# A change to a kernel

A Trainium2 kernel in raw Bass. Each change is traced through the code before it is run; then its result is given, and at the end why.

## The inputs

From the reference program:

~~~python
kernel_name = 'mk_conv_attn_hybrid_d2_conv_nchw384_r2_b14d8f'
~~~

The reference program's inputs, by name, type and shape:

~~~text
x: float32 [4, 192, 32, 32]
L0_conv_x_proj_weight: float32 [4, 38, 192]
L0_conv_dt_projs_weight: float32 [4, 192, 6]
L0_conv_dt_projs_bias: float32 [4, 192]
L0_conv_A_logs: float32 [768, 16]
L0_conv_Ds: float32 [768]
L0_conv_ln_weight: float32 [192]
L0_conv_ln_bias: float32 [192]
L1_attn_qkv_w: float32 [576, 192]
L1_attn_qkv_b: float32 [576]
L1_attn_proj_w: float32 [192, 192]
L1_attn_proj_b: float32 [192]
L1_attn_bias_table: float32 [19, 12]
L1_ffn_gate_w: float32 [192, 4]
L1_ffn_gate_b: float32 [4]
L1_ffn_w1: float32 [4, 192, 768]
L1_ffn_b1: float32 [4, 768]
L1_ffn_w2: float32 [4, 768, 192]
L1_ffn_b2: float32 [4, 192]
~~~

## The kernel

This version passes the check below. Parts that the changes do not touch are left out, as marked.

~~~python
from contextlib import ExitStack
import concourse.bass as bass
from concourse import mybir
F32 = mybir.dt.float32
BF16 = mybir.dt.bfloat16
ALU = mybir.AluOpType
ACT = mybir.ActivationFunctionType
AX = mybir.AxisListType
NB = 4
D = 192
HC = 96
HH = WW = 32
L = HH * WW
CH = 512
K = 4
N = 16
R = 6
GN_CH = 6
DD = 8
BLK = 32
NBLK = HC // BLK
SUB = BLK // DD
TILES = HC // DD
UNITS = 2 * K
HEADS = 12
DH = 16
QPART = 3
# ... lines 28 to 30 left out
START = 1
COL_DTB, COL_DS, COL_LNW, COL_LNB, COL_Q, COL_K, COL_PB = 0, 8, 16, 18, 20, 22, 24
NCOL = 26
class Own:
    def __init__(self, eng, sem):
        self.eng, self.sem, self.n = eng, sem, 0
    def __call__(self, ins):
        ins.then_inc(self.sem, 1)
        self.n += 1
        return ins
    def wait(self):
        self.eng.wait_ge(self.sem, self.n)
def prepare(nc, w, s):
# ... lines 44 to 51 stand in the diff
        wdt_rows = sb("wdt_rows", [HC, 2 * K, R])
        group = sb("group", [HC, HC])
        stats = sb("stats", [HC, 2 * NB, 2, 6])
# ... lines 55 to 58 left out
        shift = sb("shift_x", [HC, 2 * NB])
# ... lines 60 to 68 left out
        with nc.Block() as block:
            @block.sync
            def _(sp):
                for b in range(NB):
                    sp.dma_start(s.X[:, b, :, :], w.x[b].rearrange("(f p) h w -> p f (h w)", p=HC)).then_inc(x_in[b], 16)
# ... lines 74 to 96 left out
            def _(pool):
                pool.memset(s.eps5[:], 1e-5).then_inc(gp, 1)
                own = 1
# ... lines 100 to 105 left out
                step(pool.affine_select(out=s.ident[:], in_=s.ident[:], compare_op=ALU.not_equal, fill=1.0,
                                        base=0, pattern=[[-1, 128]], channel_multiplier=1))
# ... lines 108 to 110 left out
                step(pool.affine_select(out=g3, in_=g3, compare_op=ALU.is_ge, fill=0.0, base=0,
                                        pattern=[[-GN_CH, HC // GN_CH], [0, GN_CH]], channel_multiplier=1))
                pool.affine_select(out=g3, in_=g3, compare_op=ALU.is_ge, fill=0.0, base=GN_CH - 1,
                                   pattern=[[GN_CH, HC // GN_CH], [0, GN_CH]], channel_multiplier=-1).then_inc(masks, 1)
                pool.memset(s.average[:], 1.0 / D)
                step(pool.memset(s.ident_bf[:], 0.0))
                step(pool.affine_select(out=s.ident_bf[:], in_=s.ident_bf[:], compare_op=ALU.not_equal, fill=1.0,
                                        base=0, pattern=[[-1, 128]], channel_multiplier=1))
                step(pool.memset(s.sum_sel[:], 0.0))
                sel = s.sum_sel[:].rearrange("p (h c) -> p h c", c=32)
                step(pool.affine_select(out=sel, in_=sel, compare_op=ALU.not_equal, fill=1.0, base=-DH,
                                        pattern=[[-32, 4], [0, 32]], channel_multiplier=1))
                step(pool.memset(s.spread_sel[:], 0.0))
                v = s.spread_sel[:].rearrange("p s (d n) -> p s d n", d=DD)
                for part in range(QPART):
                    step(pool.affine_select(out=v, in_=v, compare_op=ALU.not_equal, fill=1.0, base=-BLK * part,
                                            pattern=[[-DD, SUB], [-1, DD], [0, N]], channel_multiplier=1))
                step(pool.memset(s.state_sel[:], 1.0))
                step(pool.affine_select(out=s.state_sel[:], in_=s.state_sel[:], compare_op=ALU.is_ge, fill=0.0, base=0,
# ... lines 130 to 136 stand in the diff
                pe.wait_ge(rows_in, 6 * 16)
                pe.transpose(ps[0:HC, 0, 0:NCOL], rows[:], s.ident[0:NCOL, 0:NCOL]).then_inc(pe_small, 1)
                pe.wait_ge(a_in, 16)
                pe.transpose(ps[:, 0, 32:32 + HC], a_rows[:], s.ident[0:HC, 0:HC]).then_inc(pe_small, 1)
# ... lines 141 to 160 left out
            def _(v):
                own = Own(v, dve)
# ... lines 163 to 190 left out
                own.wait()
                v.sem_inc(shift_ready, 1)
# ... lines 193 to 197 left out
                own.wait()
                for k in range(K):
                    for f in range(2):
# ... lines 201 to 203 left out
                        own(v.tensor_copy(s.w_xd[:, k % 2, f, 64 + BLK * r:64 + BLK * r + 2 * N], row[:, R:R + 2 * N]))
                v.wait_ge(aexp, 1)
                own(v.tensor_scalar(s.a_neg[:], a_exp[:], -1.0, None, ALU.mult))
                own.wait()
                own(v.tensor_reduce(s.d_sum[:], s.cols[:, COL_DS:COL_DS + 8].rearrange("p (k f) -> p f k", f=2),
                                    AX.X, ALU.add))
                own.wait()
                v.wait_ge(gp, 3)
                for f in range(2):
# ... lines 213 to 225 stand in the diff
        xd = sb("xd", [128, 2, L])
        dt = sb("dt", [HC, L])
        soft = sb("soft", [HC, L])
        dtu = sb("dtu", [HC, L])
        parts = sb("parts", [HC, QPART, L], BF16)
        stack = sb("stack", [HC, 2, NBLK, L], BF16)
        decay = sb("decay", [128, DR, L])
        rep = sb("rep", [128, L])
        hs = sb("hs", [128, HR, L])
        psU = ctx.enter_context(nc.psum_tensor("psU", [128, UR, CH], F32))
        psY = ctx.enter_context(nc.psum_tensor("psY", [128, 2, CH], F32))
        psP = ctx.enter_context(nc.psum_tensor("psP", [128, 2, CH], F32))
        landed = [sem(f"landed{i}") for i in range(DR)]
# ... lines 239 to 244 left out
        scan_done = sem("scan_done")
        hc_ready = sem("hc_ready")
# ... lines 247 to 250 left out
        exp_own, log_ready = sem("exp_own"), sem("log_ready")
        dt_ready, dt_stored = sem("dt_ready"), sem("dt_stored")
        dtu_ready, dtu_stored = sem("dtu_ready"), sem("dtu_stored")
# ... lines 254 to 259 stand in the diff
        def order(ui):
            f, p, r = ui // 4, ui // 2 % 2, ui % 2
            return f, p, r, p + 2 * r
        def rows_of(t):
            return BLK * (t % NBLK) + DD * (t // NBLK)
# ... lines 265 to 276 stand in the diff
                pe.sem_inc(scan_done, S0)
                pe.sem_inc(summed, SUM0 - 2)
                for first in (y_taken, hc_ready):
                    pe.sem_inc(first, START)
                def inputs(out, nb, p, c):
                    for h in range(2):
                        m = pe.matmul(out, s.w_xd[:, p, h, :], turned(s.X[:, nb, h, :], p)[:, 16 * c:16 * c + 16, :],
                                      start=(h == 0), stop=(h == 1))
                    m.then_inc(xd_proj, 1)
                def steps(nu, c):
                    f, p, r, k = order(nu)
                    pe.matmul(psP[0:HC, c, :], s.w_dt[BLK * r:BLK * r + R, p, HC * f:HC * f + HC],
                              xd[BLK * r:BLK * r + R, p, CH * c:CH * c + CH], start=True, stop=True).then_inc(z_proj, 1)
                def remainder(c, known, ready):
# ... lines 291 to 294 left out
                    m.then_inc(ready, 1)
                def skip(b, f, c):
                    pe.matmul(psY[0:HC, c, :], s.d_diag[:, f, :], s.X[:, b, f, CH * c:CH * c + CH], start=True, stop=False)
                def sum_states(n, ui, trip, c):
                    p = order(ui)[1]
                    if c == 0:
                        pe.wait_ge(hc_ready, n * TILES + (TILES + 3 * trip + 3 + START))
# ... lines 302 to 315 left out
                pe.wait_ge(dtu_ready, 1)
                pe.wait_ge(hi_ready, 1)
                for c in range(2):
                    remainder(c, 1, rest_ready)
                for c in range(2):
                    pe.wait_ge(mid_ready, c + 1)
                    remainder(c, 2, tail_ready)
# ... lines 323 to 330 stand in the diff
                        f, p, r, k = order(ui)
                        nb, nu = unit_ahead(b, ui)
                        pe.wait_ge(stacked[ui % 2], in_stack(b, ui))
                        for t in range(TILES):
                            gg, j = t // NBLK, t % NBLK
                            for c in range(2):
                                q = 2 * t + c
                                g = n * (2 * TILES) + q
                                pos = c if r == 0 else 1 - c
                                if t not in POOL_TILES:
                                    pe.wait_ge(scan_done, g + (S0 - UR + 1))
                                    pe.matmul(psU[:, q % UR, :], s.spread_sel[:, gg, :],
                                              stack[:, ui % 2, j, CH * pos:CH * pos + CH],
# ... lines 344 to 350 stand in the diff
                                        if ui in XD_UNITS:
                                            pe.wait_ge(xd_ready, b * 4 + (2 * XD_UNITS[ui] + 6))
                                        pe.wait_ge(dtu_ready, n + 2)
                                        pe.wait_ge(hi_ready, n + 2)
                                    remainder(c, 1, rest_ready)
                                if t == 7:
                                    pe.wait_ge(mid_ready, n * 2 + (c + 3))
                                    remainder(c, 2, tail_ready)
                                if t == 9:
                                    if c == 0:
                                        pe.wait_ge(xd_ready, nb * 4 + (2 * order(nu)[1] + 2))
                                    pe.wait_ge(lo_ready, n * 2 + (c + 3))
                                    steps(nu, c)
                                if t % 3 == 0:
                                    if t == 6 and ui % 4 == 0:
                                        if c == 0:
                                            pe.wait_ge(y_taken, b * 2 + (ui // 4 + 1 + START))
# ... lines 368 to 376 left out
            def _(act):
# ... lines 378 to 389 left out
                def part(i, n1, c, rest, ready):
# ... lines 391 to 413 left out
                with act.Fori(0, NB, 1) as b:
                    for ui in range(UNITS):
                        n = b * UNITS + ui
                        f, p, r, k = order(ui)
                        nb, nu = unit_ahead(b, ui)
                        for t in range(TILES):
                            col = k * (D // DD) + TILES * f + rows_of(t) // DD
                            to = at = decay[:, t % DR, :]
                            if t in POOL_TILES:
                                to = psU[:, 2 * t % UR:2 * t % UR + 2, :]
# ... lines 424 to 426 left out
                                act.wait_ge(scan_done, n * (2 * TILES) + (2 * t - 2 + S0))
                            act.wait_ge(landed[t % DR], n * (16 * TILES // DR) + (16 * (t // DR) + 16))
                            nc.scalar.activation(to, at, ACT.Exp,
                                                 scale=s.a_neg[:, col:col + 1]).then_inc(decay_ready, 1)
                            if t == 2 and ui in XD_UNITS:
# ... lines 432 to 439 stand in the diff
                                take(b if ui else (b + (NB - 1)) % NB, 1 - f, n * SUB)
                            if t == 6:
                                for c in range(2):
                                    part(1, n + 1, c, rest_ready, mid_ready)
                            if t == 8:
                                for c in range(2):
                                    part(2, n + 1, c, tail_ready, lo_ready)
                            if t == 10:
                                act.wait_ge(dtu_ready, n + 2)
# ... lines 449 to 455 left out
            def _(pool):
                pool.memset(hs[:], 0.0).then_inc(hc_ready, TILES)
                with pool.Fori(0, NB, 1) as b:
                    for ui in range(UNITS):
                        n = b * UNITS + ui
                        f, p, r, k = order(ui)
                        slot = 2 * p + r
                        nb, nu = unit_ahead(b, ui)
                        nf, np_ = order(nu)[0:2]
                        pool.wait_ge(bc_landed[slot], b * 32 + 32)
                        for t in range(TILES):
# ... lines 467 to 469 left out
                            pool.tensor_tensor(h, h, bc[:, slot, 1, :], ALU.mult).then_inc(hc_ready, 1)
                            if t + 3 in POOL_TILES:
                                i = POOL_TILES.index(t + 3)
                                pool.wait_ge(rep_landed, n * (16 * len(POOL_TILES)) + (16 * i + 16))
                                pool.tensor_tensor(rep[:], rep[:], bc[:, slot, 0, :], ALU.mult).then_inc(rep_ready, 1)
# ... lines 475 to 477 left out
                            if t == 11:
                                pool.wait_ge(tail_ready, n * 2 + 4)
                                pool.wait_ge(dtu_stored, n * 32 + 64)
                                pool.wait_ge(dt_ready, n + 3)
# ... lines 482 to 488 stand in the diff
                    f, p, r, k = order(ui)
                    t = q // 2
# ... lines 491 to 498 left out
                    v.tensor_tensor(u, u, bc[:, 2 * p + r, 0, CH * pos:CH * pos + CH], ALU.mult).then_inc(dbu_ready, 1)
                for n1 in range(2):
# ... lines 501 to 506 left out
                    v.tensor_tensor(dtu[:], dt[:], s.X[:, 0, 0, :], ALU.mult).then_inc(dtu_ready, 1)
                with v.Fori(0, NB, 1) as b:
                    for ui in range(UNITS):
# ... lines 510 to 512 left out
                        for q in range(2 * TILES):
# ... lines 514 to 539 left out
                            v.tensor_tensor_scan(h, da, du, init, ALU.mult, ALU.add).then_inc(scan_done, 1)
            @block.sync
            def _(sp):
                def keep_dt(slot):
                    sp.dma_start(s.dt_dram[slot], dt[:]).then_inc(dt_stored, 16)
                def keep_dtu(slot):
                    first = rows_of(POOL_TILES[0])
                    step = rows_of(POOL_TILES[1]) - first
                    src = dtu[first:first + DD, :]
                    sp.dma_start(s.dtu_dram[slot, 0], src).then_inc(dtu_stored, 16)
                    sp.dma_start(s.dtu_dram[slot, 1], dtu[first + step:first + step + DD, :]).then_inc(dtu_stored, 16)
                def keep_xd(p):
                    sp.dma_start(s.bc_dram[p], xd[64:128, p, :]).then_inc(xd_stored, 16)
                def load_dt(slot, t):
                    d = rows_of(t)
                    src = s.dt_dram[slot, d:d + DD, :].unsqueeze(1).broadcast_to([DD, N, L])
                    sp.dma_start(decay[:, t % DR, :], src).then_inc(landed[t % DR], 16)
# ... lines 557 to 572 stand in the diff
                sp.wait_ge(xd_stored, 32)
                load_bc(0)
                sp.wait_ge(dt_ready, 1)
                keep_dt(0)
                sp.wait_ge(dtu_ready, 1)
                keep_dtu(0)
                sp.wait_ge(dt_stored, 16)
                for t in range(DR):
# ... lines 581 to 589 stand in the diff
                    for ui in range(UNITS):
                        n = b * UNITS + ui
                        sp.wait_ge(dt_ready, n + 2)
                        keep_dt((ui + 1) % 4)
                        for t in range(TILES):
                            if t == TILES - DR:
                                sp.wait_ge(dt_stored, n * 16 + 32)
                                sp.sem_inc(rows_kept, 1)
                            sp.wait_ge(scan_done, n * (2 * TILES) + (2 * t + 2 + S0))
                            if t + DR < TILES:
                                load_dt(ui % 4, t + DR)
                            else:
                                load_dt((ui + 1) % 4, t + DR - TILES)
                            if t == POOL_TILES[0]:
                                load_rep(ui % 2, 1)
                            if t == 1:
                                sp.wait_ge(dtu_ready, n + 2)
# ... lines 607 to 625 stand in the diff
                            if t == POOL_TILES[1]:
                                sp.wait_ge(dtu_stored, n * 32 + 64)
                                load_rep((ui + 1) % 2, 0)
                for i in range(DR):
# ... lines 630 to 636 stand in the diff
    with ExitStack() as ctx:
        def sb(name, shape, dt=F32):
            return ctx.enter_context(nc.sbuf_tensor(tag + name, shape, dt))
        def sem(name):
            return ctx.enter_context(nc.semaphore(tag + name))
# ... lines 642 to 644 left out
        ps_mean = ctx.enter_context(nc.psum_tensor(tag + "ps_mean", [HC, 2, CH], F32))
# ... lines 646 to 651 left out
        def part(t, i, f):
            return t[:, i // 2, f, CH * (i % 2):CH * (i % 2) + CH]
        more = after(ctx, sb, sem, normed) if after else {}
# ... lines 655 to 733 left out
        cleared = sem("cleared")
# ... lines 735 to 756 left out
def qkv(nc, w, s):
    with ExitStack() as ctx:
        def sb(name, shape, dt=F32):
            return ctx.enter_context(nc.sbuf_tensor(name, shape, dt))
        def sem(name):
            return ctx.enter_context(nc.semaphore(name))
# ... lines 763 to 768 left out
        SLOTS = 3
        val = sb("val", [HC, SLOTS, L])
        rest = sb("qrest", [HC, SLOTS, L])
# ... lines 772 to 777 stand in the diff
        ps_v = ctx.enter_context(nc.psum_tensor("ps_v", [128, VRING, CH], F32))
        ps_mean = ctx.enter_context(nc.psum_tensor("ps_mean", [HC, CH], F32))
        ps_var = ctx.enter_context(nc.psum_tensor("ps_var", [HC, CH], F32))
# ... lines 781 to 784 left out
            sem("w_in"), sem("vb_in"), sem("p_in"), sem("tab_ext"), sem("tab_in"), sem("last_in"))
        pool_ready, w_turned, w_taken, q_proj, q_taken, v_proj, v_taken = (
# ... lines 787 to 792 stand in the diff
        squared, log_ready, dev_ready = sem("squared"), sem("log_ready"), sem("dev_ready")
        stored = [sem(f"stored{i}") for i in range(SLOTS)]
# ... lines 795 to 797 left out
        def norm_step(i, first, second):
# ... lines 799 to 801 left out
        with nc.Block() as block:
            @block.sync
            def _(sp):
                sp.dma_start(w_rows[:], w.qkvw.rearrange("(m p) d -> p m d", p=HC)).then_inc(w_in, 16)
                sp.dma_start(vb[:], w.qkvb[2 * D:3 * D].rearrange("(o d) -> o d", o=1).broadcast_to([128, D])).then_inc(vb_in, 16)
# ... lines 807 to 809 left out
                sp.dma_start(last_row[:], w.table[18:19, :].broadcast_to([19, HEADS])).then_inc(last_in, 16)
                sp.wait_ge(tab_ext, 32)
                win = bass.AP(s.ext[:, :].tensor, 0, [[HEADS, 19], [1, 19 * HEADS]])
                sp.dma_start(hankel[:].rearrange("p e h -> p (e h)"), win).then_inc(tab_in, 16)
                for i in range(NQ):
                    b, qk, f = i // 4, i // 2 % 2, i % 2
                    sp.wait_ge(lo_ready, i + 1)
# ... lines 817 to 824 stand in the diff
                    if c >= 2:
                        pool.wait_ge(mean_ready, c - 1)
# ... lines 827 to 831 left out
                    pool.tensor_tensor(q[:, 0, :], q[:, 0, :], q[:, 1, :], ALU.add).then_inc(sq_ready, 1)
                for stage in (add_halves, add_squares):
# ... lines 834 to 848 stand in the diff
                def mean(c):
                    pe.wait_ge(both_ready, c + 1)
                    if c:
# ... lines 852 to 892 left out
                for g in range(3):
                    for f in range(2):
                        t = pe.transpose(ps_w[:, g, HC * f:HC * f + HC],
# ... lines 896 to 902 stand in the diff
                def square(c):
                    act.wait_ge(centred, c + 1)
# ... lines 905 to 940 left out
            def _(v):
# ... lines 942 to 964 left out
                for i in range(NQ + 1):
                    if i < NQ:
# ... lines 967 to 973 left out
                        v.wait_ge(hi_ready, i + 1)
                        if i >= SLOTS:
                            v.wait_ge(mid_ready, i - SLOTS + 1)
                        v.tensor_tensor(rest[:, i % SLOTS, :], val[:, i % SLOTS, :], parts[:, i % SLOTS, 0, :],
                                        ALU.subtract).then_inc(rest_ready, 1)
                    if i:
                        v.wait_ge(mid_ready, i)
                        v.tensor_tensor(parts[:, (i - 1) % SLOTS, 2, :], rest[:, (i - 1) % SLOTS, :],
                                        parts[:, (i - 1) % SLOTS, 1, :],
                                        ALU.subtract).then_inc(lo_ready, 1)
                v.wait_ge(p_in, 16)
                v.wait_ge(pool_ready, 1)
                for f in range(2):
                    v.tensor_copy(p_pad[:, f, :, :, 0:DH].rearrange("p g j c -> p (g j) c"),
                                  p_rows[:, f, :].rearrange("p (g c) -> p g c", c=DH))
                    t = v.tensor_copy(p_pad[:, f, 0, 0, DH:DH + 1], s.cols[:, COL_PB + f:COL_PB + f + 1])
# ... lines 990 to 1001 stand in the diff
        def sb(name, shape, dt=F32):
            return ctx.enter_context(nc.sbuf_tensor(name, shape, dt))
        def sem(name):
            return ctx.enter_context(nc.semaphore(name))
        Q_PARTS, K_PARTS = [0, 0, 1, 1, 0, 2], [0, 1, 0, 1, 2, 0]
        KQ = DH * len(Q_PARTS)
        KM = KQ + QPART
        NHG = 3
        GH = 4
        KT = L // 128
        HALF = 2 * NHG * KT
        MAXES = GH * KT * 2
# ... lines 1014 to 1021 left out
        P = sb("P", [128, 2, GH, CH])
        v_now = sb("v_now", [128, KT, HEADS, 32])
# ... lines 1024 to 1026 left out
        R = 3
        ps1 = ctx.enter_context(nc.psum_tensor("ps1", [128, R, CH], F32))
        ps2 = ctx.enter_context(nc.psum_tensor("ps2", [128, R, CH], F32))
        assert NHG * MAXES % R == 0 and HALF * GH % R == 0
        psO = ctx.enter_context(nc.psum_tensor("psO", [128, CH], F32))
# ... lines 1032 to 1037 left out
        exp_done = sem("exp_done")
        pv_done = sem("pv_done")
        o_taken = sem("o_taken")
        misc_ready = sem("misc_ready")
        misc_taken = sem("misc_taken")
        own = sem("own_at")
# ... lines 1044 to 1064 left out
        with nc.Block() as block:
# ... lines 1066 to 1098 left out
            def _(sp):
# ... lines 1100 to 1115 left out
                with sp.Fori(0, NB, 1) as b:
                    for hg in range(NHG):
                        sp.wait_ge(misc_taken, b * MISC + (3 * hg + 2))
                        maxima(b * NHG + (hg + 1), (hg + 1) % NHG)
                        sp.wait_ge(s2_ready, (b * HALF + (hg + 1) * 2 * KT) * GH)
# ... lines 1121 to 1124 left out
            def _(pe):
                pe.sem_inc(max_done, R - 1)
                pe.sem_inc(exp_done, R)
                pe.sem_inc(pv_done, 1 + START)
                pe.sem_inc(on_ready, 1 + START)
                pe.sem_inc(o_taken, START)
                def first_scores(u, i, hg):
                    head, qt, c = u // (2 * KT), u // 2 % KT, u % 2
                    pe.wait_ge(max_done, i * MAXES + u)
                    corner = qt == 0 and c == 1
                    bank = (hg * MAXES + u) % R
# ... lines 1136 to 1142 stand in the diff
                    pe.wait_ge(exp_done, sl * GH + (head + 1))
                    bank = (((2 * hg + qc) * KT + kt) * GH + head) % R
                    corner = qc == 0 and kt == KT - 1
# ... lines 1146 to 1166 stand in the diff
                                 s.ident_bf[:]).then_inc(misc_ready, 1)
                def spread_sums(use, half, hb):
                    pe.wait_ge(o_taken, half + 1 + START)
                    pe.wait_ge(misc_taken, use)
                    pe.matmul(psM[:, :], s.sum_sel[:], o_raw[:, hb, :], start=True, stop=True).then_inc(misc_ready, 1)
                def project(b, x):
                    c, f = x // 2, x % 2
                    pe.wait_ge(misc_taken, b * MISC + (1 + PROJ[x]))
                    pe.wait_ge(on_ready, b * (2 * NHG) + (2 * NHG + c) + START)
# ... lines 1176 to 1186 left out
                def half_of(b, hg, qc, before):
                    half = b * (2 * NHG) + (2 * hg + qc)
                    nb, nhg, ni = step_ahead(b, hg, 1 + qc)
                    if qc == 0:
                        pe.wait_ge(nm_in, (b * NHG + (hg + 1)) * 16)
                        pe.wait_ge(v_set, b * NHG + (hg + 1))
                    else:
                        pe.wait_ge(stack_in[nhg], (nb + 1) * (2 * len(Q_PARTS) * 16))
                    for kt in range(KT):
                        sl = half * KT + kt
                        if kt:
                            late = (sl - 1, hg, kt - 1, half)
                        else:
                            late = (sl - 1, before[1], KT - 1, half - 1) if before else None
                        for x in range(GH):
# ... lines 1202 to 1209 stand in the diff
                            else:
                                spread_sums(before[0] * MISC + (1 + LAST_SUMS), half - 1, 1)
                        if kt == 1 and qc == 1:
                            pe.wait_ge(nmp_ready, b * NHG + (hg + 2))
                            turn_maxima(b * MISC + (1 + 3 * hg))
                        if kt >= 6 and hg == NHG - 1 and qc == 1:
                            project(b, kt - 6)
                        if kt >= 6 and hg == 0 and qc == 0 and before:
                            project(before[0], kt - 4)
                def halves(b, later):
                    for d, hg, qc in later:
                        half_of(b + d if d else b, hg, qc, (b, NHG - 1) if d else (b, hg - (1 - qc)))
                half_of(0, 0, 0, None)
                with pe.Fori(0, NB - 1, 1) as b:
# ... lines 1224 to 1231 stand in the diff
            @block.scalar
            def _(act):
                def read_sums(half, qc):
                    act.wait_ge(pv_done, half * KT + (KT + 1) + START)
                    act.wait_ge(on_ready, half + START)
                    nc.scalar.copy(o_raw[:, qc, :], psO[:, :]).then_inc(o_taken, 1)
                def log_sums(use, half):
                    act.wait_ge(misc_ready, use + 1)
                    act.wait_ge(on_ready, half + 1 + START)
# ... lines 1241 to 1245 left out
                def half_of(b, hg, qc, before):
                    half = b * (2 * NHG) + (2 * hg + qc)
# ... lines 1248 to 1250 left out
                    for kt in range(KT):
                        sl = half * KT + kt
                        act.wait_ge(pv_done, sl + START)
                        for head in range(GH):
                            act.wait_ge(s2_ready, sl * GH + (head + 1))
                            bank = (((2 * hg + qc) * KT + kt) * GH + head) % R
# ... lines 1257 to 1270 left out
                half = NB * 2 * NHG - 1
# ... lines 1272 to 1275 left out
            def _(v):
# ... lines 1277 to 1299 left out
                def half_of(b, hg, qc, before):
                    half = b * (2 * NHG) + (2 * hg + qc)
                    nb, nhg, ni = step_ahead(b, hg, 1 + qc)
# ... lines 1303 to 1328 left out
        cleared = sem("cleared")
# ... lines 1330 to 1349 left out
def experts(nc, w, s):
    with ExitStack() as ctx:
        def sb(name, shape, dt=F32):
            return ctx.enter_context(nc.sbuf_tensor(name, shape, dt))
        def sem(name):
            return ctx.enter_context(nc.semaphore(name))
# ... lines 1356 to 1371 left out
        b1_turned, logits, logits_taken, logits_turned, own, gates_ready = (
            sem("b1_turned"), sem("logits"), sem("logits_taken"), sem("logits_turned"), sem("own_ex"),
            sem("gates_ready"))
# ... lines 1375 to 1380 left out
        turned = sem("turned")
        summed = sem("res_ready")
        stored = [sem(f"res_out{c}") for c in range(2)]
# ... lines 1384 to 1526 left out
def program(nc, ins, out):
# ... lines 1528 to 1531 left out
    with ExitStack() as ctx:
        def sb(name, shape, dt=F32):
            return ctx.enter_context(nc.sbuf_tensor(name, shape, dt))
        s = Views()
        s.Y = sb("Y", [HC, NB, 2, L])
        s.cols = sb("cols", [HC, NCOL])
        s.ident = sb("ident", [128, 128])
# ... lines 1539 to 1541 left out
        s.one = sb("one", [128, 1])
        s.eps5 = sb("eps5", [128, 1])
        s.qk_dram = nc.dram_tensor("qk_parts", (NB, 2, QPART, D, L), BF16, kind="Internal").ap()
# ... lines 1545 to 1556 stand in the diff
            s.d_diag = sb2("d_diag", [HC, 2, HC])
            s.minus_bf = sb2("minus_bf", [HC, HC], BF16)
            s.a_neg = sb2("a_neg", [128, HC])
            s.spread_sel = sb2("spread_sel", [HC, SUB, 128], BF16)
            s.state_sel = sb2("state_sel", [128, SUB, BLK])
            prepare(nc, w, s)
            scan(nc, w, s)
        with ExitStack() as c2:
# ... lines 1565 to 1573 stand in the diff
                conv_out(nc, w, s)
            with nc.sbuf_tensor("Zq", [HC, NB, 2, L], F32) as z:
                s.Z = z
                qkv(nc, w, s)
            attention(nc, w, s)
        with ExitStack() as c2:
            def sb2(name, shape, dt=F32):
                return c2.enter_context(nc.sbuf_tensor(name, shape, dt))
# ... lines 1582 to 1595 left out
def kernel(**inputs):
# ... lines 1597 to 1602 left out
    for name in _INS:
        a = _np.ascontiguousarray(inputs[name])
        arrays[f"in_{name}_dram"] = a
        args.append(nc.dram_tensor(f"in_{name}_dram", a.shape, _mybir.dt.from_np(a.dtype), kind="ExternalInput").ap())
# ... lines 1607 to 1611 left out
~~~

## The check

Each version is built for the chip and then run in the instruction-level simulator with its race detector on. The run must end, and the outputs must be finite and agree with the reference within bounds. A version can fail by a data race, a semaphore race, a deadlock, NaN or inf, wrong values, a read of memory that it has not written, or a refusal by the build. The simulator fills memory that was never written with NaN and refuses most reads of bytes that still belong to an earlier tile.

## Change 1, to the kernel above

~~~diff
--- before.py
+++ after.py
@@ -44,8 +44,10 @@
     with ExitStack() as ctx:
         def sb(name, shape, dt=F32):
             return ctx.enter_context(nc.sbuf_tensor(name, shape, dt))
+        sems = []
         def sem(name):
-            return ctx.enter_context(nc.semaphore(name))
+            sems.append(nc.alloc_semaphore(name))
+            return sems[-1]
         rows = sb("rows", [NCOL, HC])
         a_rows = sb("a_rows", [HC, 128])
         wx = sb("wx", [R + 2 * N, K, D])
@@ -130,7 +132,6 @@
                                         pattern=[[N * DD, SUB], [-N, BLK]], channel_multiplier=1))
                 pool.affine_select(out=s.state_sel[:], in_=s.state_sel[:], compare_op=ALU.is_ge, fill=0.0, base=N - 1,
                                    pattern=[[-N * DD, SUB], [N, BLK]], channel_multiplier=-1).then_inc(masks, 1)
-                pool.memset(s.X[:, NB, :, :], 0.0)
             @block.tensor
             def _(pe):
                 pe.wait_ge(gp, 3)
@@ -213,13 +214,14 @@
                     own(v.tensor_scalar(s.d_diag[:, f, :], s.ident[0:HC, 0:HC], s.d_sum[:, f:f + 1], None, ALU.mult))
                 own(v.tensor_scalar(s.minus_bf[:], s.ident[0:HC, 0:HC], -1.0, None, ALU.mult))
                 own.wait()
+        nc.clear_and_free_semaphores(sems)
 def scan(nc, w, s):
     with ExitStack() as ctx:
         def sb(name, shape, dt=F32):
             return ctx.enter_context(nc.sbuf_tensor(name, shape, dt))
         def sem(name):
             return ctx.enter_context(nc.semaphore(name))
-        HR, DR, UR = 8, 4, 4
+        HR, DR, UR = 8, 6, 4
         POOL_TILES = (5, 11)
         U_TILES = TILES - len(POOL_TILES)
         bc = sb("bc", [128, 4, 2, L])
@@ -254,6 +256,7 @@
         hi_ready, mid_ready, lo_ready = sem("hi_ready"), sem("mid_ready"), sem("lo_ready")
         rest_ready, tail_ready = sem("rest_ready"), sem("tail_ready")
         stacked = [sem(f"stacked{p}") for p in range(2)]
+        hm_stored, lo_stored = sem("hm_stored"), sem("lo_stored")
         dtu_begun, rows_kept = sem("dtu_begun"), sem("rows_kept")
         S0 = UR + START
         SUM0 = 4
@@ -265,12 +268,13 @@
         def turned(ap, p):
             return ap.rearrange("p (h w) -> p w h", h=HH) if p else ap.rearrange("p (h w) -> p h w", h=HH)
         def unit_ahead(b, ui):
-            return b + (ui + 2) // UNITS, (ui + 2) % UNITS
+            return b + 1 if ui + 2 >= UNITS else b, (ui + 2) % UNITS
         def in_stack(b, ui):
-            return (b * (UNITS // 2) + (ui // 2 + 1)) * (16 * QPART * NBLK)
+            return (b * (UNITS // 2) + (ui // 2 + 1)) * STACK_INC
         def spreads_before(t):
             return 2 * (t - sum(1 for x in POOL_TILES if x < t))
         XD_UNITS = {4: 0, 6: 1}
+        STACK_INC = 16 * QPART
         with nc.Block() as block:
             @block.tensor
             def _(pe):
@@ -323,8 +327,11 @@
                 pe.wait_ge(lo_ready, 2)
                 for c in range(2):
                     steps(1, c)
+                pe.wait_ge(hc_ready, TILES + START)
                 for c in range(2):
-                    skip(NB, 0, c)
+                    for j in range(NBLK):
+                        pe.matmul(psY[BLK * j:BLK * j + BLK, c, :], s.state_sel[:, 0, :], hs[:, j, CH * c:CH * c + CH],
+                                  start=True, stop=False)
                 with pe.Fori(0, NB, 1) as b:
                     for ui in range(UNITS):
                         n = b * UNITS + ui
@@ -344,7 +351,7 @@
                                               start=True, stop=True).then_inc(dtu_spread, 1)
                                 if t == 1 and ui in XD_UNITS:
                                     pe.wait_ge(z_taken, n * 2 + 4)
-                                    inputs(psP[:, c, :], b + 1, XD_UNITS[ui], c)
+                                    inputs(psP[:, c, :], (b + 1) % NB, XD_UNITS[ui], c)
                                 if t == 5:
                                     if c == 0:
                                         pe.wait_ge(z_taken, n * 2 + 4)
@@ -432,8 +439,9 @@
                                 for c in range(2):
                                     act.wait_ge(xd_proj, b * 4 + (2 * XD_UNITS[ui] + c + 5))
                                     nc.scalar.copy(xd[:, XD_UNITS[ui], CH * c:CH * c + CH], psP[:, c, :]).then_inc(xd_ready, 1)
-                            if t == 3:
-                                act.wait_ge(stacked[ui % 2], in_stack(b, ui))
+                            if t == 4:
+                                act.wait_ge(hm_stored, n * 16 + 16)
+                                act.wait_ge(lo_stored, n * 16 + 16)
                                 act.wait_ge(dtu_ready, n + 2)
                                 nc.scalar.copy(parts[:, 0, :], dtu[:]).then_inc(hi_ready, 1)
                             if t == 4 and ui % 4 == 0:
@@ -482,7 +490,7 @@
                                 pool.sem_inc(dtu_begun, 1)
                                 pool.tensor_tensor(dtu[:].rearrange("p (a e) -> p a e", a=HH),
                                                    dt[:].rearrange("p (a e) -> p a e", a=HH),
-                                                   turned(s.X[:, nb, nf, :], np_), ALU.mult).then_inc(dtu_ready, 1)
+                                                   turned(s.X[:, b if nb is b else (b + 1) % NB, nf, :], np_), ALU.mult).then_inc(dtu_ready, 1)
             @block.vector
             def _(v):
                 def product(n, ui, q, b):
@@ -557,16 +565,19 @@
                 def load_rep(slot, i):
                     src = s.dtu_dram[slot, i].unsqueeze(1).broadcast_to([DD, N, L])
                     sp.dma_start(rep[:], src).then_inc(rep_landed, 16)
-                def load_bc(slot):
+                def load_bc(slot, which=(0, 1)):
                     p, r = slot // 2, slot % 2
-                    for i in range(2):
+                    for i in which:
                         at = BLK * r + N * i
                         src = s.bc_dram[p, at:at + N, :].unsqueeze(0).broadcast_to([DD, N, L])
                         sp.dma_start(bc[:, slot, i, :], src).then_inc(bc_landed[slot], 16)
-                def stack_up(part, slot):
-                    for j in range(NBLK):
-                        sp.dma_start(stack[BLK * part:BLK * part + BLK, slot, j, :],
-                                     parts[BLK * j:BLK * j + BLK, part, :]).then_inc(stacked[slot], 16)
+                def keep_parts(slot, first, n, stored):
+                    sp.dma_start(s.parts_dram[slot, first:first + n].rearrange("a p l -> p a l"),
+                                 parts[:, first:first + n, :]).then_inc(stored, 16)
+                def stack_up(slot):
+                    for part in range(QPART):
+                        sp.dma_start(stack[BLK * part:BLK * part + BLK, slot, :, :],
+                                     s.parts_dram[slot, part].rearrange("(j r) l -> r j l", j=NBLK)).then_inc(stacked[slot], 16)
                 for p in range(2):
                     sp.wait_ge(xd_ready, 2 * p + 2)
                     keep_xd(p)
@@ -581,9 +592,14 @@
                     load_dt(0, t)
                 sp.wait_ge(dtu_stored, 32)
                 load_rep(0, 0)
-                for part, (ready, n) in enumerate(((hi_ready, 1), (mid_ready, 2), (lo_ready, 2))):
-                    sp.wait_ge(ready, n)
-                    stack_up(part, 0)
+                sp.wait_ge(hi_ready, 1)
+                sp.wait_ge(mid_ready, 2)
+                keep_parts(0, 0, 2, hm_stored)
+                sp.wait_ge(lo_ready, 2)
+                keep_parts(0, 2, 1, lo_stored)
+                sp.wait_ge(hm_stored, 16)
+                sp.wait_ge(lo_stored, 16)
+                stack_up(0)
                 load_bc(1)
                 load_bc(2)
                 with sp.Fori(0, NB, 1) as b:
@@ -607,19 +623,23 @@
                                 keep_dtu((ui + 1) % 2)
                             if t == 2 and ui in (5, 6, 7, 0):
                                 sp.wait_ge(hc_ready, n * TILES + (TILES + START))
-                                load_bc((ui - 5) % UNITS)
-                            if t == 3:
-                                sp.wait_ge(hi_ready, n + 2)
-                                stack_up(0, (ui + 1) % 2)
+                                load_bc((ui - 5) % UNITS, (0,))
+                            if t == 4 and ui in (5, 6, 7, 0):
+                                load_bc((ui - 5) % UNITS, (1,))
                             if t == 4 and ui in XD_UNITS:
                                 sp.wait_ge(xd_ready, b * 4 + (2 * XD_UNITS[ui] + 6))
                                 keep_xd(XD_UNITS[ui])
                             if t == 5:
                                 sp.wait_ge(mid_ready, n * 2 + 4)
-                                stack_up(1, (ui + 1) % 2)
+                                keep_parts((ui + 1) % 2, 0, 2, hm_stored)
+                            if t == 6:
+                                sp.wait_ge(lo_ready, n * 2 + 4)
+                                keep_parts((ui + 1) % 2, 2, 1, lo_stored)
                             if t == 7:
-                                sp.wait_ge(lo_ready, n * 2 + 4)
-                                stack_up(2, (ui + 1) % 2)
+                                sp.wait_ge(hm_stored, n * 16 + 32)
+                                sp.sem_inc(rows_kept, 1)
+                                sp.wait_ge(lo_stored, n * 16 + 32)
+                                stack_up((ui + 1) % 2)
                             if t == 10 and ui in XD_UNITS:
                                 sp.wait_ge(xd_stored, b * 32 + (16 * XD_UNITS[ui] + 48))
                                 sp.sem_inc(rows_kept, 1)
@@ -630,7 +650,7 @@
                     sp.wait_ge(landed[i], NB * UNITS * (16 * TILES // DR) + 16)
                 for i in range(3):
                     sp.wait_ge(bc_landed[i], NB * 32 + 32)
-                sp.wait_ge(stacked[0], (NB * UNITS // 2 + 1) * (16 * QPART * NBLK))
+                sp.wait_ge(stacked[0], (NB * UNITS // 2 + 1) * STACK_INC)
                 sp.wait_ge(rep_landed, NB * UNITS * (16 * len(POOL_TILES)) + 16)
                 sp.wait_ge(dtu_stored, NB * UNITS * 32 + 32)
 def layer_norm(nc, s, src, dst, tag, after=None):
@@ -772,6 +792,9 @@
         parts = sb("qparts", [HC, SLOTS, QPART, L], BF16)
         hankel = sb("hankel", [19, 19, HEADS])
         last_row = sb("last_row", [19, HEADS])
+        corners = sb("corners", [19, 2, HEADS, 19])
+        pick = sb("pick", [19, 2, 128], BF16)
+        corner_parts = sb("corner_parts", [19, 2, QPART, HEADS, 19], BF16)
         RING = 4
         ps_w = ctx.enter_context(nc.psum_tensor("ps_w", [128, RING, CH], F32))
         VRING = 2
@@ -787,6 +810,8 @@
             sem("pool_ready"), sem("w_turned"), sem("w_taken"), sem("q_proj"), sem("q_taken"), sem("v_proj"), sem("v_taken"))
         own_v, hi_ready, rest_ready, mid_ready, lo_ready, padded, corner, corner_turned = (
             sem("own_v"), sem("qhi"), sem("qrestr"), sem("qmid"), sem("qlo"), sem("padded"), sem("corner"), sem("corner_turned"))
+        corner_own = sem("corner_own")
+        corner_split, corner_in = sem("corner_split"), sem("corner_in")
         both_ready, sq_ready = sem("both_ready"), sem("sq_ready")
         mean_ready, var_ready = sem("mean_ready"), sem("var_ready")
         centred, normed = sem("centred"), sem("normed")
@@ -817,8 +842,17 @@
                     sp.wait_ge(mid_ready, i + 1)
                     sp.dma_start(s.qk_dram[b, qk, :, HC * f:HC * f + HC, :].rearrange("a p l -> p a l"),
                                  parts[:, i % SLOTS, :, :]).then_inc(stored[i % SLOTS], 16)
+                sp.wait_ge(pool_ready, 4)
+                for i, rows in enumerate((s.first_rows, s.last_rows)):
+                    for part in range(QPART):
+                        sp.dma_start(rows[19 * part:19 * part + 19, :], pick[:, i, :]).then_inc(corner_in, 16)
+                sp.wait_ge(corner_split, 1)
+                for i, stack in enumerate((s.corner_q, s.corner_k)):
+                    for part in range(QPART):
+                        sp.dma_start(stack[19 * part:19 * part + 19, :, :], corner_parts[:, i, part, :, :]).then_inc(corner_in, 16)
                 for i in range(SLOTS):
                     sp.wait_ge(stored[i], 16 * len(range(i, NQ, SLOTS)))
+                sp.wait_ge(corner_in, 4 * QPART * 16)
             @block.gpsimd
             def _(pool):
                 def add_halves(c):
@@ -834,15 +868,16 @@
                     for c in range(2):
                         stage(c)
                 pool.memset(p_pad[:], 0.0).then_inc(pool_ready, 1)
-                pool.memset(s.shift[:], 0.0).then_inc(pool_ready, 1)
+                pool.memset(pick[:], 0.0).then_inc(pool_ready, 1)
                 pool.wait_ge(pool_ready, 2)
-                pool.affine_select(out=s.shift[:], in_=s.shift[:], compare_op=ALU.not_equal, fill=1.0, base=128 - 19,
-                                   pattern=[[-1, 128]], channel_multiplier=1).then_inc(pool_ready, 1)
+                for i, base in enumerate((0, 128 - 19)):
+                    pool.affine_select(out=pick[:, i, :], in_=pick[:, i, :], compare_op=ALU.not_equal, fill=1.0, base=base,
+                                       pattern=[[-1, 128]], channel_multiplier=1).then_inc(pool_ready, 1)
                 for c in range(2, 2 * NB):
                     add_halves(c)
                     add_squares(c)
                 pool.wait_ge(corner, 2)
-                pool.affine_select(out=s.corner_q[:], in_=s.corner_q[:], compare_op=ALU.is_ge, fill=0.0, base=0,
+                pool.affine_select(out=corners[:, 0, :, :], in_=corners[:, 0, :, :], compare_op=ALU.is_ge, fill=0.0, base=0,
                                    pattern=[[0, HEADS], [1, 19]], channel_multiplier=-1).then_inc(corner, 1)
             @block.tensor
             def _(pe):
@@ -896,7 +931,7 @@
                                          p_pad[:, f, g, :, :].rearrange("p j c -> p (j c)"), s.ident[0:HC, 0:HC])
                 pe.wait_ge(corner, 3)
                 for h in range(HEADS):
-                    t = pe.transpose(ps_w[0:19, 3, 19 * h:19 * h + 19], s.corner_q[:, h, :], s.ident[0:19, 0:19])
+                    t = pe.transpose(ps_w[0:19, 3, 19 * h:19 * h + 19], corners[:, 0, h, :], s.ident[0:19, 0:19])
                 t.then_inc(corner_turned, 1)
             @block.scalar
             def _(act):
@@ -990,12 +1025,23 @@
                 t.then_inc(padded, 1)
                 v.wait_ge(tab_in, 16)
                 v.wait_ge(last_in, 16)
-                v.tensor_copy(s.corner_q[:], hankel[:].rearrange("p e h -> p h e")[:, :, ::-1]).then_inc(corner, 1)
+                v.tensor_copy(corners[:, 0, :, :], hankel[:].rearrange("p e h -> p h e")[:, :, ::-1]).then_inc(corner, 1)
                 v.wait_ge(corner, 1)
-                v.tensor_tensor(s.corner_q[:], s.corner_q[:], last_row[:].unsqueeze(2).broadcast_to([19, HEADS, 19]),
+                v.tensor_tensor(corners[:, 0, :, :], corners[:, 0, :, :], last_row[:].unsqueeze(2).broadcast_to([19, HEADS, 19]),
                                 ALU.subtract).then_inc(corner, 1)
                 v.wait_ge(corner_turned, 1)
-                v.tensor_copy(s.corner_k[:].rearrange("p h j -> p (h j)"), ps_w[0:19, 3, 0:19 * HEADS])
+                own = Own(v, corner_own)
+                own(v.tensor_copy(corners[:, 1, :, :].rearrange("p h j -> p (h j)"), ps_w[0:19, 3, 0:19 * HEADS]))
+                own.wait()
+                for part in range(QPART):
+                    m = v.tensor_copy(corner_parts[:, :, part, :, :], corners[:])
+                    if part == QPART - 1:
+                        m.then_inc(corner_split, 1)
+                    else:
+                        own(m)
+                        own.wait()
+                        own(v.tensor_tensor(corners[:], corners[:], corner_parts[:, :, part, :, :], ALU.subtract))
+                        own.wait()
                 v.tensor_copy(s.w_proj[:], ps_w[:, 0:3, 0:D])
 def attention(nc, w, s):
     with ExitStack() as ctx:
@@ -1136,7 +1182,7 @@
                     m = pe.matmul(ps1[:, bank, :], qs[0:KQ, hg, head, 128 * qt:128 * qt + 128],
                                   ks[0:KQ, hg, head, CH * c:CH * c + CH], start=True, stop=not corner)
                     if corner:
-                        m = pe.matmul(ps1[:, bank, CH - 19:CH], s.ident[0:19, :], s.corner_q[:, GH * hg + head, :],
+                        m = pe.matmul(ps1[:, bank, CH - 19:CH], s.first_rows[:], s.corner_q[:, GH * hg + head, :],
                                       start=False, stop=True)
                     m.then_inc(s1_ready, 1)
                 def second_scores(sl, hg, qc, kt, head):
@@ -1146,21 +1192,17 @@
                     m = pe.matmul(ps2[:, bank, :], ks[0:KM, hg, head, 128 * kt:128 * kt + 128],
                                   qs[0:KM, hg, head, CH * qc:CH * qc + CH], start=True, stop=not corner)
                     if corner:
-                        m = pe.matmul(ps2[:, bank, 0:19], s.shift[:], s.corner_k[:, GH * hg + head, :],
+                        m = pe.matmul(ps2[:, bank, 0:19], s.last_rows[:], s.corner_k[:, GH * hg + head, :],
                                       start=False, stop=True)
                     m.then_inc(s2_ready, 1)
-                def values(part, sl, hg, kt, half):
-                    if part == 0:
-                        pe.wait_ge(exp_done, sl * GH + (GH + R))
-                        if kt == 0:
-                            pe.wait_ge(o_taken, half + START)
-                    cols = slice(CH // 2 * part, CH // 2 * (part + 1))
+                def values(sl, hg, kt, half):
+                    pe.wait_ge(exp_done, sl * GH + (GH + R))
+                    if kt == 0:
+                        pe.wait_ge(o_taken, half + START)
                     for head in range(GH):
-                        m = pe.matmul(psO[32 * head:32 * head + 32, cols], v_now[:, kt, GH * hg + head, :],
-                                      P[:, kt % 2, head, cols], start=(kt == 0 and part == 0),
-                                      stop=(kt == KT - 1 and part == 1))
-                    if part == 1:
-                        m.then_inc(pv_done, 1)
+                        m = pe.matmul(psO[32 * head:32 * head + 32, :], v_now[:, kt, GH * hg + head, :],
+                                      P[:, kt % 2, head, :], start=(kt == 0), stop=(kt == KT - 1))
+                    m.then_inc(pv_done, 1)
                 def turn_maxima(use):
                     pe.wait_ge(misc_taken, use)
                     pe.transpose(psM[0:QPART * 32, 0:64].bitcast(BF16), nmp[:].rearrange("p a r -> p (a r)"),
@@ -1202,8 +1244,8 @@
                             for u in ahead(qc, kt, before)[x]:
                                 first_scores(u, ni, nhg)
                             second_scores(sl, hg, qc, kt, x)
-                            if late and x in (1, 2):
-                                values(x - 1, *late)
+                            if late and x == 2:
+                                values(*late)
                         if kt == 2 and before:
                             if hg or qc:
                                 spread_sums(in_psM(b, hg, qc), half - 1, 1 - qc)
@@ -1224,8 +1266,7 @@
                     halves(b, LATER)
                 halves(NB - 1, LATER[:-1])
                 half = NB * 2 * NHG - 1
-                for part in range(2):
-                    values(part, half * KT + KT - 1, NHG - 1, KT - 1, half)
+                values(half * KT + KT - 1, NHG - 1, KT - 1, half)
                 spread_sums((NB - 1) * MISC + (1 + LAST_SUMS), half, 1)
                 project(NB - 1, 2)
                 project(NB - 1, 3)
@@ -1545,12 +1586,13 @@
         s.dt_dram = nc.dram_tensor("dt_rows", (4, HC, L), F32, kind="Internal").ap()
         s.dtu_dram = nc.dram_tensor("dtu_rows", (2, 2, DD, L), F32, kind="Internal").ap()
         s.bc_dram = nc.dram_tensor("bc_rows", (2, 2 * BLK, L), F32, kind="Internal").ap()
+        s.parts_dram = nc.dram_tensor("dtu_parts", (2, QPART, HC, L), BF16, kind="Internal").ap()
         s.nm_dram = nc.dram_tensor("max_parts", (QPART * 32, 128), BF16, kind="Internal").ap()
         s.ext = nc.dram_tensor("table_twice", (37, HEADS), F32, kind="Internal").ap()
         with ExitStack() as c2:
             def sb2(name, shape, dt=F32):
                 return c2.enter_context(nc.sbuf_tensor(name, shape, dt))
-            s.X = sb2("X", [HC, NB + 1, 2, L])
+            s.X = sb2("X", [HC, NB, 2, L])
             s.d_sum = sb2("d_sum", [HC, 2])
             s.w_xd = sb2("w_xd", [HC, 2, 2, 128])
             s.w_dt = sb2("w_dt", [BLK + R, 2, D])
@@ -1565,9 +1607,10 @@
             def sb2(name, shape, dt=F32):
                 return c2.enter_context(nc.sbuf_tensor(name, shape, dt))
             s.w_proj = sb2("w_proj", [128, 3, D])
-            s.corner_q = sb2("corner_q", [19, HEADS, 19])
-            s.corner_k = sb2("corner_k", [19, HEADS, 19])
-            s.shift = sb2("shift", [19, 128])
+            s.corner_q = sb2("corner_q", [QPART * 19, HEADS, 19], BF16)
+            s.corner_k = sb2("corner_k", [QPART * 19, HEADS, 19], BF16)
+            s.first_rows = sb2("first_rows", [QPART * 19, 128], BF16)
+            s.last_rows = sb2("last_rows", [QPART * 19, 128], BF16)
             s.V = sb2("V", [128, NB, 8, HEADS, 32])
             with nc.sbuf_tensor("Z", [HC, NB, 2, L], F32) as z, nc.sbuf_tensor("raw", [HC, NB, 2, L], F32) as raw:
                 s.Z, s.raw = z, raw
~~~

### Trace

1. Hunks in order.
- prepare: semaphores come from `nc.alloc_semaphore`, released by `nc.clear_and_free_semaphores(sems)` after the Block; the memset of `s.X[:, NB]` goes.
- scan: `DR` 4 to 6; new `hm_stored`, `lo_stored`; `unit_ahead`, `in_stack`, `STACK_INC` = 48.
- PE: `skip(NB, 0, c)` becomes zero matmuls from `hs`; `inputs` takes `(b + 1) % NB`.
- ACT: the hi copy moves from t 3 to t 4 with new waits. Pool: X index wraps.
- SP: `load_bc` split over t 2 and t 4; stacking goes through `s.parts_dram`.
- qkv: `corners`, `pick`, `corner_parts`, three semaphores; corner tables split into bf16 parts.
- attention: corner matmuls with K = 57; `values` as one 512-column matmul per head.
- program: `parts_dram`; X shrinks to NB; new corner tiles.

2. Prepare semaphores. Does the clear meet a live wait or a pending DMA? The call stands after `with nc.Block()`, at the ExitStack level, so each engine's stream of that block precedes it in the code. The waits for `x_in` are left out. What the clear orders against scan's opening `pe.sem_inc(scan_done, S0)` lies in the builder; the Trainium skill does not say. No printed line shows a fault, so this remains a residual doubt.

3. Ring of 6. `16 * TILES // DR` = 32. ACT wait at n=0: t=0 gives 16, t=6 gives 32; n=1, t=0 gives 48. SP: the prologue loads tiles 0..5 (16 per slot), and each unit adds two per slot. End: 32·32+16 = 1040, matching the final wait. Reuse of `decay[:, t % DR]` follows `scan_done` n·24+2t+2+S0, both scans of tile t. `TILES - DR` = 6: SP waits `dt_stored` n·16+32 before loading the next unit's tile 0; the prologue gives 16 and unit n's `keep_dt` another 16. The counts agree. `dt_dram` slot (ui+1)%4 is reread through the next unit's t=5 and rewritten three units after that.

4. Does SP's earlier lo wait deadlock? At t=6 SP waits `lo_ready` 2n+4, made by ACT at t=8. ACT t=8 needs decay tile 8, which SP loaded at t=2, and `tail_ready` from PE at t=7. PE t=7 needs `mid_ready` from ACT t=6, which needs tile 6 (SP t=0) and `rest_ready` from PE t=5, whose `hi_ready` comes from ACT t=4. ACT t=4 waits `hm_stored` and `lo_stored` n·16+16: prologue 16 at n=0, otherwise unit n-1's SP t=5 and t=6. At t=5 SP waits for mid from ACT t=6, after issuing `load_rep(ui % 2, 1)` in the same trip. All edges point to work already issued; no cycle appears. PE's wait for the next unit's stack is met by SP t=7, well before unit n+1.

5. `parts` reuse. Hi is rewritten only after both stores of the previous unit; mid and lo follow on ACT in order. SP's t=5 store has no wait on `hi_ready`, but mid derives from `rest_ready`, which PE produced after waiting `hi_ready` n+2. Ordered.

6. `parts_dram`. The store to slot (ui+1)%2 is read after `hm_stored` and `lo_stored` n·16+32, the full counts, so DRAM write-then-read is ordered by completion, as the Trainium skill's DMA page requires. The next store to that slot is two units later; by then PE waited `stacked`, the spreads fed scans, and SP waited `scan_done`. The `stack` slot overwritten at t=7 was last read by PE in unit n-1, covered by the same chain. Contents: `(j r) l -> r j l` places row 32j+r at partition r, block j, as before. Counts: slot 0 gets 48 in the prologue; unit 2 waits 96, supplied by unit 1; unit 1 waits 48 on slot 1 from unit 0. End 17·48, right.

7. `load_bc`. At ui=5 slot 0 is reloaded after `hc_ready` n·12+13, hence after unit 4's last pool multiply; the second half at t=4 follows on the same queue. Each reload still adds 32, matching `b * 32 + 32`. `bc_dram` rewriting by `keep_xd` at ui 4 and 6 comes after scans of units that waited for the loads. Closed.

8. Zero matmuls. `hs` is memset by Pool with +12, PE itself adds `START` 1, and PE waits 13. Could a scan overwrite `hs[:, 0:3]` first? The first scan needs a product, tile 0 is not a pool tile, and its `dtu_spread` comes from PE after these matmuls; matmuls complete in program order. `state_sel[:, 0, :]` is [128, 32], output rows 32j..32j+31, three quadrants covering 96 rows. Each `start=True` clears only its own quadrant, so no partial sum is lost; the result is zero, as the zero X gave.

9. Wrapped X. At b=3, `(b + 1) % NB` = 0, while `nb` in waits remains b+1, so the semaphore counts keep rising. `nb is b` holds for ui<6 because `unit_ahead` returns b itself. The values for units 32 and 33 are finite and no unit uses them. `(b + (NB - 1)) % NB` in the passing take shows that register form is accepted.

10. Space. Decay grows 2·4096 bytes and X shrinks 2·1024·4 = 8192: zero net in scan. qkv adds 1824+512+2736 and saves 912 in corner tables, about 4.2 KiB; its total cannot be formed, but X and the scan rings are gone there.

11. Corner build. `pool_ready`: p_pad 1, pick 2, selects 3 and 4; SP waits 4. The selects put ones at j=p and j=p+109. Twelve DMAs give 192 = `4 * QPART * 16`. On DVE: the copy of the turned table, `own.wait()`, then copy, wait, subtract, wait, twice, and a last copy raising `corner_split`. `corners[:, 0]` is changed only after `corner_turned`, so PE has read it. PE's transpose waits `corner` 3. SP queues these after its qk stores, so nothing earlier waits on them. Operands: fp32 minus bf16 as in the existing `rest` step, and the views have three free dimensions.

12. Corner use. `first_rows` [57,128] against `corner_q` [57,19] sums the three parts into row p; both bf16, both start at partition 0. All 57 rows of each are written by three 19-row DMAs, waited by `corner_in`.

13. `values`. It needs `exp_done` 4sl'+7 with sl'=sl-1, i.e. 4sl+3; `second_scores` at x=2 waits the same 4sl+3 just before it. No new block. Columns are 512 fp32, one bank; `start` at kt=0 clears each head's own quadrant. `pv_done` still rises once per tile, and the `o_taken` wait remains.

14. Weighing. Riskiest new access: SP's DRAM re-read of `parts_dram`, closed by `sp.wait_ge(lo_stored, n * 16 + 32)`. The bulk semaphore clear is the remaining doubt. The forecast is a pass.

Verdict before the run: it passes the check (chance of passing: 80 in 100).

### Result

The version failed with a semaphore race.

~~~text
SemaphoreRace: PE (I-260) increments semaphore 115:scan_done from 0 to 5 but is not ordered after Pool (I-256), which cleared it: on hardware the increment may land before that and be discarded.
~~~

## Trying a fix

The message says that Pool's I-256 clears semaphore 115, and that PE's I-260 raises `scan_done` from 0 to 5 without being ordered after it. The 5 is `S0`: `UR` 4 plus `START` 1. The change's `nc.clear_and_free_semaphores(sems)` runs on Pool after prepare's Block and hands its numbers back, so `scan_done` gets one of them. PE opens scan with `pe.sem_inc(scan_done, S0)` and waits for nothing of Pool's. On the chip the clear can come after that increment and wipe it out. Step 2 left this order as a doubt. Every engine's first use of a reused number needs the clear behind it, `y_taken` and `hc_ready` too. One barrier right after the clear covers them all; a wait before PE's increment would not cover every other engine. No other printed line makes this call.

~~~diff
--- before.py
+++ after.py
@@ -216,4 +216,5 @@
                 own.wait()
         nc.clear_and_free_semaphores(sems)
+        nc.all_engine_barrier()
 def scan(nc, w, s):
     with ExitStack() as ctx:
~~~

No engine leaves the barrier before Pool has reached it, and Pool reaches it after its clear in its own stream. PE's increment of `scan_done` and every other first use in scan then follow the clear. The barrier adds no count to a kernel semaphore and no tile. The risks are that the build does not take the call at this place, or that a later fault was hidden by this early stop. The trace found no such fault, so a pass is likely. Chance of passing: 77 in 100.

The patched version passed the check.

The run bears out the missing order after the clear, and no further fault showed in the simulator; the patched version was not run on a chip. The patch cures the fault and keeps every hunk of the change, none of which a run tested alone. It gives up any overlap of the engines' first work in `scan` with the clear.

## Why change 1 failed

The rule is that an increment that is to count after the clear of its semaphore must be ordered after that clear. It comes from the message. Before the change no printed line of `prepare` cleared its semaphores: they were entered with `ctx.enter_context(nc.semaphore(name))`, and what that emits on exit is not printed.

If the opening increment were lost on a chip, waits that count it, such as `pe.wait_ge(scan_done, g + (S0 - UR + 1))`, would fall short and could hang; not run.

The trace in hindsight. Step 2 looked at the right line and asked the wrong half of the question. It placed the clear after the streams of its own block, then left its order against PE's opening increment to "the builder". "No printed line shows a fault" took a missing order for a harmless one. The printed code gave grounds to forecast a failure, though what the call emits is not printed: the clear runs on some engine, freed numbers can be handed out again, and no barrier stands between `nc.clear_and_free_semaphores(sems)` and `def scan(nc, w, s):`.

Step 14 then ranked the DRAM re-read as the riskiest access and kept the clear only as a remaining doubt.

Step 10's sum for qkv is loose: the new tiles add 1824 + 512 + 2736 = 5072 bytes per partition, the two corner tables shrink by 912, and `shift` to two bf16 row tables is even, giving 4160 bytes, about 4.1 KiB. The patched version passed with all other hunks unchanged, so no other fault was met in the simulator.

To carry over. When a change clears and frees semaphores between two phases, find what orders the next phase's first use of each number that may be reused after the clear, on each engine that makes such a use; the clear's earlier place in the code does not by itself give that order on another engine.
